# A change to a kernel

A Trainium2 kernel in raw Bass. Each change is traced through the code before it is run; then its result is given, and at the end why.

## The inputs

From the reference program:

~~~python
kernel_name = 'mk_adj_preln_d2_adj_512_d3a94c'
~~~

The reference program's inputs, by name, type and shape:

~~~text
x: float32 [128, 128, 512]
adj: bool [128, 128, 128]
L0_gnn_map_w: float32 [512, 512]
L0_gnn_map_b: float32 [512]
L0_gnn_q_w: float32 [512, 512]
L0_gnn_q_b: float32 [512]
L0_gnn_k_w: float32 [512, 512]
L0_gnn_k_b: float32 [512]
L0_gnn_gcn_map_w: float32 [512, 512]
L0_gnn_gcn_map_b: float32 [512]
L0_gnn_gcn_W: float32 [64, 64]
L1_gnn_Wq: float32 [512, 256]
L1_gnn_Wk: float32 [512, 256]
L1_gnn_Wv: float32 [512, 256]
L1_gnn_Wo: float32 [256, 512]
L1_gnn_bo: float32 [512]
~~~

## The kernel

This version passes the check below. Parts that the changes do not touch are left out, as marked.

~~~python
from contextlib import ExitStack
import numpy as np
import concourse.bass as bass
from concourse import mybir
from concourse.alu_op_type import AluOpType as ALU
ACT = mybir.ActivationFunctionType
AX_X = mybir.AxisListType.X
F32 = mybir.dt.float32
F32R = mybir.dt.float32r
BF16 = mybir.dt.bfloat16
F16 = mybir.dt.float16
I32 = mybir.dt.int32
U8 = mybir.dt.uint8
P = 128
B, D = 128, 512
KT = D // P
QUAD = 4
GROUPS = B // QUAD
DH = 64
H0, H1 = 8, 4
PAIRS0, PAIRS1 = H0 // 2, H1 // 2
INNER = H1 * DH
HB = 4
RING = 20
VW = DH + 2
F16_SCALE = 2.0 ** 14
H_NORM2 = float(D)
EXPONENT_BITS = 0x7F800000
THRESHOLD = 0.1
SCALE = DH ** -0.5
# ... lines 31 to 39 left out
LN_OPS = 5 + 4 * NEWTON
SCALE_STEPS = 6
NORM_OPS = 3 + 4 * NEWTON
BASE = 2
def count(n):
    return BASE + n
# ... lines 46 to 68 left out
    first = count(LN_OPS * (first_graph // 2))
# ... lines 70 to 91 left out
def power_of_two(nc, dve, chain, first, bound2, y, scale, inverse, exponent, least=1e-30):
# ... lines 93 to 96 left out
    nc.vector.tensor_scalar(y, y, F16_SCALE, None, ALU.mult).then_inc(chain, 1)
    dve.wait_ge(chain, first + 3)
    nc.vector.tensor_tensor(scale.bitcast(I32), y.bitcast(I32), exponent, ALU.bitwise_and).then_inc(chain, 1)
    dve.wait_ge(chain, first + 4)
    nc.vector.reciprocal(inverse, scale).then_inc(chain, 1)
    dve.wait_ge(chain, first + 5)
def column_norms(nc, out, ones, squares, kts):
    for kt in range(kts):
        last = nc.tensor.matmul(out, ones, squares[:, kt], start=(kt == 0), stop=(kt == kts - 1))
    return last
def small_constants(nc, consts, sem):
    for n, value in enumerate((-0.5, 1.5, LN_EPS, -1.0)):
        ins = nc.gpsimd.memset(consts[:, n], value)
    ins.then_inc(sem, 1)
def split_products(pe, out, lhs_hi, lhs_lo, rhs_hi, rhs_lo, kts):
    last = None
    n = 0
    for kt in range(kts):
        for a, b in ((lhs_hi, rhs_hi), (lhs_hi, rhs_lo), (lhs_lo, rhs_hi)):
# ... lines 116 to 126 stand in the diff
            return ctx.enter_context(nc.sbuf_tensor(name, shape, dt))
        def bank(name):
            return ctx.enter_context(nc.psum_tensor(name, [P, 512], F32))
        def sem(name):
            return ctx.enter_context(nc.semaphore(name))
        w_hi = {k: sb(f"w{k}_hi", [P, KT, D], F16) for k in "qkmv"}
        w_lo = {k: sb(f"w{k}_lo", [P, KT, D], F16) for k in "qkmv"}
        space = sb("space", [P, 2 * QUAD * 2 * D], F16)[:]
        stage = {k: space[:, n * 2 * KT * D:(n + 1) * 2 * KT * D].bitcast(F32).rearrange("p (k n) -> p k n", k=KT)
# ... lines 136 to 142 stand in the diff
        kb = sb("kb", [P, KT])
        bcols = sb("bcols", [P, 4, KT])
        qk = next_layer["room"]
        q_sb = qk[:, 0:2 * KT * D].rearrange("p (g b n) -> p g b n", g=2, b=KT)
        k_sb = qk[:, 2 * KT * D:4 * KT * D].rearrange("p (g b n) -> p g b n", g=2, b=KT)
        raw = [qk[:, n * KT * D:(n + 1) * KT * D].rearrange("p (k n) -> p k n", k=KT) for n in range(5)]
        raw_mapT, raw_map, raw_q, raw_k, raw_g = raw
        gw_bd = qk[:, 5 * KT * D:5 * KT * D + P]
        gb_rows = qk[:, 5 * KT * D + P:5 * KT * D + P + KT * P].rearrange("p (k n) -> p k n", k=KT)
        stage["m"] = raw_mapT
        h16 = sb("h16", [P, 2, 2 * D], F16)
        n16 = sb("n16", [P, 2, 2 * D], F16)
        xg = next_layer["xg"]
# ... lines 156 to 162 stand in the diff
        ones_col = sb("ones_col", [P, 1])
        nT = space.rearrange("p (g j k n) -> p g j k n", g=2, j=QUAD, k=2 * KT)
        v32 = sb("v32", [P, 2, D])
        v_hi = sb("v_hi", [P, 2, QUAD, H0 * VW], F16)
# ... lines 167 to 174 stand in the diff
        mask = sb("mask", [P, 2, QUAD, P], BF16)
        bound = sb("bound", [P, 2, QUAD])
        negmax = sb("negmax", [P, 2, HB])
        zsum = sb("zsum", [P, 4, HB])
        probs = sb("probs", [P, HB, P])
        cprobs = sb("cprobs", [P, HB, P])
        c16 = sb("c16", [P, 2, 2, HB, P], F16)
        cpT = sb("cpT", [P, 4, 2 * HB, P], F16)
# ... lines 183 to 204 stand in the diff
        cpT_loaded = [sem(f"cpT_loaded{n}") for n in range(2)]
        pj_ready, s_ready, av_ready = pe_sems = [sem(n) for n in ("pj_ready", "s_ready", "av_ready")]
        relu_done, hhi_done, q_done, k_done, sq_done, nhi_done, exp_done, cph_done, vhi_done = act_sems = [
            sem(n) for n in ("relu_done", "hhi_done", "q_done", "k_done", "sq_done", "nhi_done", "exp_done", "cph_done",
                             "vhi_done")]
        bn_done, sum_done, n_done, epi_chain, hlo_done, m_done, v_done, nlo_done, negmax_done, cp_done, cpl_done = dve_sems = [
            sem(n) for n in ("bn_done", "sum_done", "n_done", "epi_chain", "hlo_done", "m_done", "v_done",
                             "nlo_done", "negmax_done", "cp_done", "cpl_done")]
# ... lines 213 to 219 stand in the diff
        block = ctx.enter_context(nc.Block())
        @block.sync
        def _(sp):
            def load_weight(dst, src, loaded):
                sp.dma_start(dst, src.rearrange("(k p) n -> p k n", p=P)).then_inc(loaded, 16)
            def load_graph(g, j):
                if g:
                    sp.wait_ge(relu_done, count(QUAD * (g - 1) + j + 1))
# ... lines 228 to 245 stand in the diff
                sp.wait_ge(hlo_done, count(QUAD * g + j + 1))
                if g >= 2:
                    sp.wait_ge(pj_ready, count(16 * (g - 1)))
# ... lines 249 to 254 left out
            def transpose_p(n):
# ... lines 256 to 258 left out
                sp.dma_start_transpose(cpT[:, n % 4], c16[:, n % 2].rearrange("p s h n -> p (s h n)")).then_inc(
# ... lines 260 to 263 left out
            def store(t, j):
                sp.wait_ge(res_done, count(QUAD * t + j + 1))
                sp.dma_start(x1t[t, j], o_sb[:, j % 2]).then_inc(o_stored[j % 2], 16)
            for j in range(QUAD):
                transpose_h(0, j)
            for j in range(QUAD):
# ... lines 270 to 275 stand in the diff
                load_graph(2, j)
            def group(t):
                proj, ahead = t + 1 < GROUPS, t + 2 < GROUPS
                for u in range(8):
                    if not proj and u == 2:
# ... lines 281 to 283 left out
                        for n in range(QUAD):
                            sp.dma_start(xg[:, n], x1t[0, n]).then_inc(next_layer["x_loaded"][n], 16)
                        sp.wait_ge(s_ready, count(8 * (GROUPS - 1)))
                        for (dst, loaded), w in zip(next_layer["weights"], next_weights):
                            sp.dma_start(dst, w.rearrange("(k p) n -> p k n", p=P)).then_inc(loaded, 16)
# ... lines 289 to 308 left out
        @block.gpsimd
        def _(pool):
# ... lines 311 to 324 stand in the diff
                if t >= 2:
                    pool.wait_ge(negmax_done, count(2 * QUAD * (t - 1)))
                    pool.wait_ge(epi_chain, count(EPI_OPS * 2 * QUAD * (t - 1)))
                nc.gpsimd.tensor_scalar(bound[:, par, :], mask_u8[:, par, :, 0], EXCLUDED, THRESHOLD_SCALED, ALU.mult, ALU.add)
                nc.gpsimd.tensor_scalar(mask[:, par], mask_u8[:, par], NEG0, None, ALU.mult).then_inc(mask_ready, 1)
            def head_norms(g, j):
                pool.wait_ge(sum_done, count(QUAD * g + j + 2))
                n2, r, a, vh = (norm_st[:, n, j:j + 2] for n in range(4))
                minus_half, three_halves = (consts[:, n].rearrange("p (j h) -> p j h", j=2) for n in range(2))
                link = chained(pool, norm_chain, count(NORM_OPS * (2 * g + j // 2)), NORM_OPS)
                link(nc.gpsimd.tensor_scalar(n2, n2, NORM_EPS2, None, ALU.max))
                rsqrt_steps(nc, link, r, n2, vh, a, minus_half, three_halves)
            def normalise(g, j):
                heads = m_sb[:, j].rearrange("p (h c) -> p h c", h=H0)
                pool.wait_ge(norm_chain, count(NORM_OPS * (2 * g + j // 2 + 1)))
                nc.gpsimd.tensor_tensor(heads, heads, norm_st[:, 1, j].unsqueeze(2).to_broadcast([P, H0, DH]),
                                        ALU.mult).then_inc(n_done, 1)
            def v_low(g, j):
                dst, high = (v[:, g % 2, j].rearrange("p (h c) -> p h c", h=H0)[:, :, 0:DH] for v in (v_lo, v_hi))
                pool.wait_ge(vhi_done, count(QUAD * g + j + 1))
                nc.gpsimd.tensor_tensor(dst, v32[:, j % 2].rearrange("p (h c) -> p h c", h=H0), high,
                                        ALU.subtract).then_inc(vlo_done, 1)
            def add_residual(t, j):
                pool.wait_ge(xres_loaded[j % 2], 16 * (2 * t + j // 2 + 1))
                pool.wait_ge(epi_chain, count(EPI_OPS * (8 * t + 2 * j + 2)))
                nc.gpsimd.tensor_tensor(o_sb[:, j % 2], o_sb[:, j % 2], xres[:, j % 2], ALU.add).then_inc(res_done, 1)
# ... lines 351 to 367 stand in the diff
                    if proj and 1 <= u <= QUAD:
                        v_low(t + 1, u - 1)
                    if proj and u in (2, 4):
                        head_norms(t + 1, u - 2)
                        normalise(t + 1, u - 2)
                        normalise(t + 1, u - 1)
# ... lines 374 to 386 left out
        def _(act):
            for s in act_sems:
                act.sem_inc(s, BASE)
            def relu(g, j):
                act.wait_ge(ln_chain, count(LN_OPS * (2 * g + j // 2 + 1)))
                act.wait_ge(hlo_done, count(QUAD * g + j - 1))
                nc.scalar.activation(h32[:, j % 2], xg[:, j], ACT.Relu, bias=ln_st[:, j, 11:12],
                                     scale=ln_st[:, j, 10:11]).then_inc(relu_done, 1)
            def h_high(g, j):
                act.wait_ge(relu_done, count(QUAD * g + j + 1))
# ... lines 397 to 408 stand in the diff
                act.wait_ge(sum_done, count(QUAD * g + j))
                nc.scalar.activation(sq[:], m_sb[:, j], ACT.Square).then_inc(sq_done, 1)
            def n_high(g, j):
                act.wait_ge(n_done, count(QUAD * g + j + 1))
                act.wait_ge(nT_loaded[j % 2], 16 * (2 * g + j // 2))
                nc.scalar.activation(n16[:, j % 2, 0:D], m_sb[:, j], ACT.Copy, scale=F16_SCALE).then_inc(nhi_done, 1)
            def v_high(g, j):
                act.wait_ge(v_done, count(QUAD * g + j + 1))
                dst = v_hi[:, g % 2, j].rearrange("p (h c) -> p h c", h=H0)[:, :, 0:DH]
                nc.scalar.copy(dst, v32[:, j % 2].rearrange("p (h c) -> p h c", h=H0)).then_inc(vhi_done, 1)
            def exps(n):
# ... lines 420 to 423 left out
                for hh in range(HB):
                    i = slot(hh)
                    last = nc.scalar.activation(probs[:, i], probs[:, i], ACT.Exp, bias=negmax[:, u % 2, i:i + 1], scale=-1.0,
                                                accum_out=zsum[:, u % 4, hh:hh + 1])
                last.then_inc(exp_done, 1)
            def p_high(n):
                act.wait_ge(cp_done, count(n + 1))
                act.wait_ge(cpT_loaded[n % 2], 16 * (n // 2))
                nc.scalar.activation(c16[:, n % 2, 0], cprobs[:], ACT.Copy, scale=F16_SCALE).then_inc(cph_done, 1)
# ... lines 433 to 464 stand in the diff
                for u in range(8):
                    n = 8 * t + u
                    if proj and 1 <= u <= QUAD:
                        square(t + 1, u - 1)
                        v_high(t + 1, u - 1)
# ... lines 470 to 484 left out
        def _(dve):
            for s in (*dve_sems, next_layer["bn_done"]):
                dve.sem_inc(s, BASE)
            nc.vector.memset(gb_rows, 0.0).then_inc(prep_zero, 1)
            def stats(g, j):
                dve.wait_ge(x_loaded[j], 16 * (g + 1))
                row_stats(nc, dve, xg[:, j], ln_st[:, j], bn_done, count(2 * (QUAD * g + j)))
            def h_low(g, j):
                dve.wait_ge(hhi_done, count(QUAD * g + j + 1))
# ... lines 494 to 506 stand in the diff
                    dve.wait_ge(n_done, count(QUAD * (g - 1) + j + 1))
                nc.vector.tensor_reduce(norm_st[:, 0, j], sq[:].rearrange("p (h c) -> p h c", h=H0), AX_X,
                                        ALU.add).then_inc(sum_done, 1)
            def n_low(g, j):
                dve.wait_ge(nhi_done, count(QUAD * g + j + 1))
                nc.vector.scalar_tensor_tensor(n16[:, j % 2, D:], m_sb[:, j], F16_SCALE, n16[:, j % 2, 0:D], ALU.mult,
                                               ALU.subtract).then_inc(nlo_done, 1)
# ... lines 514 to 531 left out
            def epilogue(n):
                t, u = divmod(n, 8)
                j, half = u // 2, u % 2
                first = count(EPI_OPS * n)
# ... lines 536 to 538 left out
                nc.vector.scalar_tensor_tensor(den, zsum[:, u % 4], v_den[:], av[:, :, DH], ALU.mult,
                                               ALU.add).then_inc(epi_chain, 1)
                dve.wait_ge(epi_chain, first + 1)
                nc.vector.reciprocal(rec, den).then_inc(epi_chain, 1)
                dve.wait_ge(epi_chain, first + 2)
                if half == 0:
                    dve.wait_ge(o_stored[j % 2], BASE + 16 * (2 * t + j // 2))
# ... lines 546 to 560 stand in the diff
                             w_st[:, n, 3:4], exponent[:], least)
            def weight_low(n, kind):
# ... lines 563 to 621 stand in the diff
                for u in range(8):
                    n = 8 * t + u
                    select_similar(n)
                    if ahead and 3 <= u < 3 + QUAD:
                        h_low(t + 2, u - 3)
                    if proj and 4 <= u:
                        n_low(t + 1, u - 4)
# ... lines 629 to 646 left out
                    if not proj and 2 <= u < 2 + QUAD:
                        j = u - 2
                        dve.wait_ge(next_layer["x_loaded"][j], 16)
# ... lines 650 to 655 left out
        def _(pe):
            for s in pe_sems:
                pe.sem_inc(s, BASE)
            def by_channel(kind, g, b, out):
                cols = slice(b * P, (b + 1) * P)
                split_products(nc.tensor, out, lambda k: w_hi[kind][:, k, cols], lambda k: w_lo[kind][:, k, cols],
                               lambda k: hT[:, g % 2, k, :], lambda k: hT[:, g % 2, KT + k, :], KT).then_inc(pj_ready, 1)
            def by_node(kind, g, j, out):
                cols = slice(j * P, (j + 1) * P)
                split_products(nc.tensor, out, lambda k: hT[:, g % 2, k, cols], lambda k: hT[:, g % 2, KT + k, cols],
# ... lines 666 to 694 stand in the diff
                cols = slice(j * P, (j + 1) * P)
                if u < 2:
                    pe.wait_ge(q_done, count(QUAD * t + 2 * u + 2))
                    pe.wait_ge(k_done, count(QUAD * t + 2 * u + 2))
# ... lines 699 to 702 left out
                for pl in range(2):
                    pr = 2 * half + pl
                    for b in range(2):
                        rows = slice(DH * b, DH * b + DH)
                        nc.tensor.matmul(ps_s[n % 2][:, b, pl * P:(pl + 1) * P], q_sb[rows, t % 2, pr, cols], k_sb[rows, t % 2, pr, cols],
                                         start=True, stop=True)
                for pl in range(2):
                    pr = 2 * half + pl
                    for i, (x_part, y_part) in enumerate(((0, 0), (0, 1), (1, 0))):
                        for b in range(2):
                            rows = slice(DH * b, DH * b + DH)
                            mm = nc.tensor.matmul(ps_c[n % 2][:, b, pl * P:(pl + 1) * P], nT[rows, t % 2, j, KT * x_part + pr],
                                                  nT[rows, t % 2, j, KT * y_part + pr], start=(i == 0), stop=(i == 2))
                mm.then_inc(s_ready, 1)
            def weigh_values(n):
# ... lines 718 to 722 left out
                for hh in range(HB):
                    hd = HB * half + hh
                    for i, (probs_part, v_part) in enumerate(((0, v_hi), (0, v_lo), (1, v_hi))):
# ... lines 726 to 775 stand in the diff
            def group(t):
                proj = t + 1 < GROUPS
                for u in range(8):
                    n = 8 * t + u
                    if proj and u < QUAD:
                        project_m(t + 1, u)
                    elif proj:
# ... lines 783 to 795 left out
def layer1(nc, prepared, x1, adj, bo, out):
    with ExitStack() as ctx:
        def sb(name, shape, dt=F32):
            return ctx.enter_context(nc.sbuf_tensor("l1_" + name, shape, dt))
        def bank(name):
            return ctx.enter_context(nc.psum_tensor("l1_" + name, [P, 512], F32))
        def sem(name):
            return ctx.enter_context(nc.semaphore("l1_" + name))
# ... lines 804 to 806 left out
        squares = {k: sb(f"w{k}_squares", [P, *s], BF16) for k, s in widths.items()}
        w_st = sb("w_st", [P, 4, 4])
        unscale = {k: w_st[:, n, 3:4] for n, k in enumerate("qkvo")}
        exponent = sb("exponent", [P, 1], I32)
        ones = sb("ones", [P, P], BF16)
        raw = {k: dst for k, (dst, _) in zip("qkvo", prepared["weights"])}
        bo_rows = sb("bo_rows", [P, D])
        q_sb = sb("q_sb", [P, 2, PAIRS1, QUAD * P])
        k_sb = sb("k_sb", [P, 2, PAIRS1, QUAD * P])
        v_hi = sb("v_hi", [P, 2, QUAD, INNER], F16)
        v_lo = sb("v_lo", [P, 2, QUAD, INNER], F16)
# ... lines 818 to 829 left out
        probs = sb("probs", [P, HB, P])
# ... lines 831 to 836 left out
        o_sb = sb("o_sb", [P, 2, D])
        ps_s = ctx.enter_context(nc.psum_tensor("l1_ps_s", [P, 2, 512], F32))
        ps_av, ps_o = bank("ps_av"), bank("ps_o")
        ps_pj = [bank("ps_pj0"), bank("ps_pj1")]
# ... lines 841 to 846 left out
        s_consts, prep_hi, prep_lo = sem("s_consts"), sem("prep_hi"), sem("prep_lo")
        squares_done, norm_ready, scale_chain, prep_ones = (
            sem(n) for n in ("squares_done", "norm_ready", "scale_chain", "prep_ones"))
# ... lines 850 to 853 left out
        relu_done, hhi_done, q_done, k_done, vhi_done, exp_done, phi_done, ahi_done = act_sems = [
            sem(n) for n in ("relu_done", "hhi_done", "q_done", "k_done", "vhi_done", "exp_done", "phi_done", "ahi_done")]
# ... lines 856 to 929 left out
            def h_low(i):
                pool.wait_ge(hhi_done, count(i + 1))
                nc.gpsimd.tensor_tensor(h16[:, i % 2, D:], h32[:, i % 2], h16[:, i % 2, 0:D],
                                        ALU.subtract).then_inc(hlo_done, 1)
# ... lines 934 to 961 left out
            def relu(i):
                st = ln_st[:, i % (2 * QUAD)]
                act.wait_ge(ln_chain, count(LN_OPS * (i // 2 + 1)))
                act.wait_ge(hlo_done, count(i - 1))
                nc.scalar.activation(h32[:, i % 2], row(i), ACT.Relu, bias=st[:, 11:12], scale=st[:, 10:11]).then_inc(relu_done, 1)
            def h_high(i):
                act.wait_ge(relu_done, count(i + 1))
                act.wait_ge(hT_loaded[i % 2], 16 * (i // 2))
                nc.scalar.copy(h16[:, i % 2, 0:D], h32[:, i % 2]).then_inc(hhi_done, 1)
# ... lines 971 to 977 left out
            def v_high(i):
                act.wait_ge(vp_ready, count(i + 1))
                if i >= 2 * QUAD:
                    act.wait_ge(av_ready, count(i - 2 * QUAD + 1))
                nc.scalar.copy(v_hi[:, i // QUAD % 2, i % QUAD], ps_pj[1][:, 0:INNER]).then_inc(vhi_done, 1)
# ... lines 983 to 1038 left out
            def stats(i):
                loaded, value = row_loaded(i)
                dve.wait_ge(loaded, value)
                row_stats(nc, dve, row(i), ln_st[:, i % (2 * QUAD)], bn_done, count(2 * i))
            def h_low(i):
                dve.wait_ge(hhi_done, count(i + 1))
                nc.vector.tensor_tensor(h16[:, i % 2, D:], h32[:, i % 2], h16[:, i % 2, 0:D],
                                        ALU.subtract).then_inc(hlo_done, 1)
# ... lines 1047 to 1056 left out
            def normalise(n):
                dve.wait_ge(exp_done, count(n + 1))
                nc.vector.reciprocal(rec[:], zsum[:, n % 2]).then_inc(rec_done, 1)
                dve.wait_ge(rec_done, count(n + 1))
                nc.vector.tensor_tensor(nprobs[:], probs[:], rec[:].unsqueeze(2).to_broadcast([P, HB, P]),
                                        ALU.mult).then_inc(np_done, 1)
# ... lines 1063 to 1141 left out
            def project_v(i):
                g, j = divmod(i, QUAD)
                pe.wait_ge(vlo_done, count(i))
                cols = slice(j * P, (j + 1) * P)
                split_products(nc.tensor, ps_pj[1][:, 0:INNER], lambda k: hT[:, g % 2, k, cols], lambda k: hT[:, g % 2, KT + k, cols],
                               lambda k: w_hi["v"][:, k, :], lambda k: w_lo["v"][:, k, :], KT).then_inc(vp_ready, 1)
# ... lines 1148 to 1209 left out
def build(nc, ap):
    x1 = nc.dram_tensor("x1_scratch", (B, P, D), F32, kind="Internal").ap()
    with ExitStack() as ctx:
        room = ctx.enter_context(nc.sbuf_tensor("room", [P, 2 * KT * D + 2 * KT * 2 * D], F32))
        keys = 4 * KT * D
        spaces = [room[:, keys + n * KT * INNER:keys + (n + 1) * KT * INNER] for n in range(4)]
        prepared = {
# ... lines 1217 to 1223 stand in the diff
            "bn_done": ctx.enter_context(nc.semaphore("l1_bn_done")),
            "ln_chain": ctx.enter_context(nc.semaphore("l1_ln_chain")),
        }
        layer0(nc, prepared, [ap["wq"], ap["wk"], ap["wv"], ap["wo"]], ap["x"], ap["adj"], ap["map_w"], ap["map_wT"], ap["map_b"], ap["q_wT"], ap["q_b"], ap["k_wT"], ap["k_b"],
               ap["gmap_w"], ap["gmap_b"], ap["gcn_WT"], x1)
# ... lines 1229 to 1246 left out
~~~

## The check

Each version is built for the chip and then run in the instruction-level simulator with its race detector on. The run must end, and the outputs must be finite and agree with the reference within bounds. A version can fail by a data race, a semaphore race, a deadlock, NaN or inf, wrong values, a read of memory that it has not written, or a refusal by the build. The simulator fills memory that was never written with NaN and refuses most reads of bytes that still belong to an earlier tile.

## Change 1, to the kernel above

~~~diff
--- before.py
+++ after.py
@@ -116,11 +116,6 @@
             last = pe.matmul(out, a(kt), b(kt), start=(n == 0), stop=(n == 3 * kts - 1))
             n += 1
     return last
-def identity(nc, pool, matrix, s_ident):
-    nc.gpsimd.memset(matrix, 0.0).then_inc(s_ident, 1)
-    pool.wait_ge(s_ident, 1)
-    nc.gpsimd.affine_select(out=matrix, in_=matrix, compare_op=ALU.not_equal, fill=1.0, base=0,
-                            pattern=[[-1, P]], channel_multiplier=1).then_inc(s_ident, 1)
 def layer0(nc, next_layer, next_weights, x, adj, map_w, map_wT, map_b, q_wT, q_b, k_wT, k_b, gmap_w, gmap_b, gcn_WT, x1):
     with ExitStack() as ctx:
         def sb(name, shape, dt=F32):
@@ -136,7 +131,6 @@
                  for n, k in enumerate("qk")}
         hT = sb("hT", [P, 2, 2 * KT, QUAD * P], F16)
         stage["v"] = hT[:, 1].rearrange("p k n -> p (k n)").bitcast(F32).rearrange("p (k n) -> p k n", k=KT)
-        ident = next_layer["ident"]
         mb = sb("mb", [P, D])
         vb = sb("vb", [P, D])
         qb = sb("qb", [P, KT])
@@ -156,7 +150,6 @@
         h32 = sb("h32", [P, 2, D])
         ln_st = next_layer["ln_st"][:, 0:QUAD]
         m_sb = sb("m_sb", [P, QUAD, D])
-        bias_rows = m_sb[:, 0:2]
         sq = sb("sq", [P, D])
         norm_st = sb("norm_st", [P, 4, QUAD, H0])
         consts = sb("consts", [P, 4, 2 * H0])
@@ -167,8 +160,8 @@
         v_lo = sb("v_lo", [P, 2, QUAD, H0 * VW], F16)
         v_den = sb("v_den", [P, 1])
         w_st = sb("w_st", [P, 4, 4])
-        unscale = {k: w_st[:, n, 3:4] for n, k in enumerate("qkvm")}
-        v_scale = w_st[:, 2, 2:4]
+        unscale = {k: w_st[:, n, 3:4] for n, k in enumerate("mvqk")}
+        v_scale = w_st[:, 1, 2:4]
         exponent = sb("exponent", [P, 1], I32)
         ones = sb("ones", [P, P], BF16)
         mask_u8 = sb("mask_u8", [P, 2, QUAD, P], U8)
@@ -183,22 +176,27 @@
         epi_st = sb("epi_st", [P, 2, HB])
         xres = sb("xres", [P, 2, D])
         o_sb = sb("o_sb", [P, 2, D])
-        squares = [t.rearrange("p a n -> p (a n)").bitcast(BF16).rearrange("p (k n) -> p k n", k=KT)
-                   for t in (o_sb[:], m_sb[:, 2:4])]
+        bias_rows = [t[:].rearrange("p h n -> p (h n)") for t in (probs, cprobs)]
+        squares = {k: t.rearrange("p s h n -> p (s h n)").bitcast(BF16).rearrange("p (k n) -> p k n", k=KT)
+                   for k, t in (("m", cpT[:, 0:2]), ("v", cpT[:, 2:4]), ("q", c16[:].rearrange("p a s h n -> p a (s h) n")), ("k", cpT[:, 0:2]))}
         ps_sc = [ctx.enter_context(nc.psum_tensor(f"ps_sc{n}", [P, 2, 512], F32)) for n in range(2)]
         ps_s = [both[:, :, 0:2 * P] for both in ps_sc]
         ps_c = [both[:, :, 2 * P:] for both in ps_sc]
         ps_av = [bank("ps_av0"), bank("ps_av1")]
         ps_pj = [bank("ps_pj0"), bank("ps_pj1")]
-        ps_norm = [ps_av[1][:], ps_sc[1][:, 0], ps_sc[1][:, 1], ps_av[0][:]]
+        ps_norm = {"m": ps_av[0][:], "v": ps_av[1][:], "q": ps_sc[1][:, 0], "k": ps_sc[1][:, 1]}
+        ps_bias = {"q": ps_av[0][:, 0:KT], "k": ps_av[1][:, 0:KT]}
         const_loaded = sem("const_loaded")
         x_loaded = [sem(f"x_loaded{j}") for j in range(QUAD)]
         mapT_loaded, map_loaded, q_loaded, k_loaded, g_loaded = (sem(f"{n}_loaded") for n in ("mapT", "map", "q", "k", "g"))
         mask_loaded = [sem(f"mask_loaded{n}") for n in range(2)]
         xres_loaded = [sem(f"xres_loaded{n}") for n in range(2)]
         o_stored = [sem(f"o_stored{n}") for n in range(2)]
-        s_ident, prep_zero, prep_mm, prep_stage, prep_hi, prep_lo, prep_bias, prep_done = (
-            sem(n) for n in ("s_ident", "prep_zero", "prep_mm", "prep_stage", "prep_hi", "prep_lo", "prep_bias", "prep_done"))
+        s_ident, prep_zero, prep_mm, prep_stage, prep_hi, prep_lo, prep_done = (
+            sem(n) for n in ("s_ident", "prep_zero", "prep_mm", "prep_stage", "prep_hi", "prep_lo", "prep_done"))
+        gw_loaded, vb_chain, vb_ready = sem("gw_loaded"), sem("vb_chain"), sem("vb_ready")
+        bias_chain = {k: sem(f"{k}b_chain") for k in "qk"}
+        bias_ready = {k: sem(f"{k}b_ready") for k in "qk"}
         squares_done, norm_ready, scale_chain = sem("squares_done"), sem("norm_ready"), sem("scale_chain")
         hT_loaded = [sem(f"hT_loaded{n}") for n in range(2)]
         nT_loaded = [sem(f"nT_loaded{n}") for n in range(2)]
@@ -213,7 +211,12 @@
         mask_ready, res_done, ln_chain, norm_chain, vlo_done = pool_sems = [
             sem(n) for n in ("mask_ready", "res_done", "ln_chain", "norm_chain", "vlo_done")]
         EPI_OPS = 3
-        BIAS_STEPS = 1 + 2 * KT + 4
+        def projected(kind, g, n):
+            if g == 0:
+                return count(KT * "mvqk".index(kind) + n + 1)
+            return count(16 * g + {"m": 1, "v": 2, "q": 9, "k": 10}[kind] + 2 * n)
+        def projection_bank(kind, g, n):
+            return ps_pj[(n if g == 0 else "mvqk".index(kind)) % 2]
         adjt = adj.rearrange("(g j) p d -> g p j d", j=QUAD)
         x1t = x1.rearrange("(g j) p d -> g j p d", j=QUAD)
         xrt = x.rearrange("(g j) p d -> g j p d", j=QUAD)
@@ -228,18 +231,21 @@
                 sp.dma_start(xg[:, j], xrt[g, j]).then_inc(x_loaded[j], 16)
             for j in range(QUAD):
                 load_graph(0, j)
+            sp.wait_ge(prep_zero, 2)
+            for n in range(2):
+                sp.dma_start(gw_bd[DH * n:DH * n + DH, DH * n:DH * n + DH], gcn_WT).then_inc(gw_loaded, 16)
+            def load_columns(n, b, loaded):
+                with nc.allow_non_contiguous_dma("512 floats, once"):
+                    sp.dma_start(bcols[:, n, :], b.rearrange("(k p) -> p k", p=P)).then_inc(loaded, 16)
+            load_columns(3, gmap_b, gw_loaded)
+            load_weight(raw_mapT, map_wT, mapT_loaded)
+            load_weight(raw_g, gmap_w, g_loaded)
             load_weight(raw_map, map_w, map_loaded)
             load_weight(raw_q, q_wT, q_loaded)
+            sp.dma_start(mb[:], map_b.partition_broadcast(P)).then_inc(const_loaded, 16)
+            for n, b in enumerate((map_b, q_b, k_b)):
+                load_columns(n, b, const_loaded)
             load_weight(raw_k, k_wT, k_loaded)
-            sp.dma_start(mb[:], map_b.partition_broadcast(P)).then_inc(const_loaded, 16)
-            for n, b in enumerate((map_b, q_b, k_b, gmap_b)):
-                with nc.allow_non_contiguous_dma("512 floats, once"):
-                    sp.dma_start(bcols[:, n, :], b.rearrange("(k p) -> p k", p=P)).then_inc(const_loaded, 16)
-            sp.wait_ge(prep_zero, 2)
-            for n in range(2):
-                sp.dma_start(gw_bd[DH * n:DH * n + DH, DH * n:DH * n + DH], gcn_WT).then_inc(const_loaded, 16)
-            load_weight(raw_g, gmap_w, g_loaded)
-            load_weight(raw_mapT, map_wT, mapT_loaded)
             for n in range(2):
                 sp.dma_start(mask_u8[:, n], adjt[n]).then_inc(mask_loaded[n], 16)
             def transpose_h(g, j):
@@ -270,6 +276,7 @@
                 load_graph(1, j)
             load_residual(0, 0)
             load_residual(0, 1)
+            sp.wait_ge(prep_lo, 3)
             for j in range(QUAD):
                 transpose_n(0, j)
                 transpose_h(1, j)
@@ -311,14 +318,11 @@
             for s in (*pool_sems, *o_stored, next_layer["ln_chain"]):
                 pool.sem_inc(s, BASE)
             nc.gpsimd.memset(gw_bd, 0.0).then_inc(prep_zero, 1)
-            identity(nc, pool, ident[:], s_ident)
-            nc.gpsimd.memset(v_hi[:], 1.0)
-            nc.gpsimd.memset(v_lo[:], 0.0)
             nc.gpsimd.memset(ones[:], 1.0)
+            nc.gpsimd.memset(ones_col[:], 1.0)
             nc.gpsimd.memset(exponent[:], EXPONENT_BITS).then_inc(s_ident, 1)
-            nc.gpsimd.memset(ones_col[:], 1.0)
             small_constants(nc, consts, s_ident)
-            pool.wait_ge(s_ident, 4)
+            pool.wait_ge(s_ident, 2)
             def convert_mask(t):
                 par = t % 2
                 pool.wait_ge(mask_loaded[par], 16 * (t // 2 + 1))
@@ -351,17 +355,18 @@
             def factors(g, j, width):
                 layer_norm_factors(nc, pool, bn_done, ln_chain, QUAD * g + j, width, ln_st, consts)
             factors(0, 0, QUAD)
+            nc.gpsimd.memset(v_hi[:], 1.0).then_inc(s_ident, 1)
+            nc.gpsimd.memset(v_lo[:], 0.0).then_inc(s_ident, 1)
             convert_mask(0)
-            pool.wait_ge(prep_mm, 3 * KT + 2)
-            pool.wait_ge(prep_lo, 4)
+            pool.wait_ge(s_ident, 4)
+            for j in (0, 2):
+                head_norms(0, j)
+                normalise(0, j)
+                normalise(0, j + 1)
             pool.wait_ge(mask_ready, count(1))
             factors(1, 0, QUAD)
             for j in range(QUAD):
                 v_low(0, j)
-                if j % 2:
-                    head_norms(0, j - 1)
-                    normalise(0, j - 1)
-                    normalise(0, j)
             def group(t):
                 proj, ahead = t + 1 < GROUPS, t + 2 < GROUPS
                 for u in range(8):
@@ -397,12 +402,12 @@
                 act.wait_ge(hT_loaded[j % 2], 16 * (2 * g + j // 2))
                 nc.scalar.copy(h16[:, j % 2, 0:D], h32[:, j % 2]).then_inc(hhi_done, 1)
             def q_copy(g, b):
-                act.wait_ge(pj_ready, count(16 * g + 8 + 2 * b + 1))
-                nc.scalar.activation(q_sb[:, g % 2, b], ps_pj[0][:], ACT.Identity, bias=qb[:, b:b + 1],
+                act.wait_ge(pj_ready, projected("q", g, b))
+                nc.scalar.activation(q_sb[:, g % 2, b], projection_bank("q", g, b)[:], ACT.Identity, bias=qb[:, b:b + 1],
                                      scale=unscale["q"]).then_inc(q_done, 1)
             def k_copy(g, b):
-                act.wait_ge(pj_ready, count(16 * g + 8 + 2 * b + 2))
-                nc.scalar.activation(k_sb[:, g % 2, b], ps_pj[1][:], ACT.Identity, bias=kb[:, b:b + 1],
+                act.wait_ge(pj_ready, projected("k", g, b))
+                nc.scalar.activation(k_sb[:, g % 2, b], projection_bank("k", g, b)[:], ACT.Identity, bias=kb[:, b:b + 1],
                                      scale=unscale["k"]).then_inc(k_done, 1)
             def square(g, j):
                 act.wait_ge(m_done, count(QUAD * g + j + 1))
@@ -433,32 +438,51 @@
             def weight_high(n, kind):
                 act.wait_ge(scale_chain, SCALE_STEPS * (n + 1) - 1)
                 nc.scalar.activation(w_hi[kind][:], stage[kind], ACT.Copy, scale=w_st[:, n, 2:3]).then_inc(prep_hi, 1)
-            for n, kind in enumerate(["q"] * KT + ["k"] * KT + ["v"] * KT):
-                if n < QUAD:
-                    relu(0, n)
-                    h_high(0, n)
+            def stage_product(kind, kt):
+                n = KT * "vqk".index(kind) + kt
                 act.wait_ge(prep_mm, n + 1)
-                nc.scalar.activation(stage[kind][:, n % KT, :], ps_pj[n % 2][:], ACT.Copy,
+                nc.scalar.activation(stage[kind][:, kt, :], ps_sc[0][:, n % 2], ACT.Copy,
                                      scale=SCALE if kind == "q" else 1.0).then_inc(prep_stage, 1)
-                if n in (KT - 1, 2 * KT - 1):
-                    act.wait_ge(prep_stage, n + 1)
-                    nc.scalar.activation(squares[n // KT], stage[kind], ACT.Square).then_inc(squares_done, 1)
-                if n == 2 * KT - 1:
-                    weight_high(0, "q")
-            weight_high(1, "k")
-            weight_high(2, "v")
-            weight_high(3, "m")
-            act.wait_ge(prep_bias, BIAS_STEPS)
+            def weight_squares(kind):
+                act.wait_ge(prep_stage, KT * ("vqk".index(kind) + 1))
+                if kind == "k":
+                    act.wait_ge(norm_ready, 1)
+                nc.scalar.activation(squares[kind], stage[kind], ACT.Square).then_inc(squares_done, 1)
+            for j in range(QUAD):
+                relu(0, j)
+                h_high(0, j)
+            weight_high(0, "m")
+            for j in range(KT):
+                stage_product("v", j)
+            weight_squares("v")
+            square(0, 0)
+            weight_high(1, "v")
+            for j in range(KT):
+                if j:
+                    square(0, j)
+                stage_product("q", j)
+            weight_squares("q")
+            act.wait_ge(s_ident, 4)
+            v_high(0, 0)
+            weight_high(2, "q")
+            for j in range(1, QUAD):
+                v_high(0, j)
+            for j in range(KT):
+                n_high(0, j)
+                stage_product("k", j)
+                relu(1, j)
+                h_high(1, j)
+            weight_squares("k")
             act.wait_ge(prep_done, 1)
-            for j in range(QUAD):
-                square(0, j)
-                v_high(0, j)
+            act.wait_ge(bias_ready["q"], 2)
+            q_copy(0, 0)
+            q_copy(0, 1)
+            weight_high(3, "k")
+            q_copy(0, 2)
+            q_copy(0, 3)
+            act.wait_ge(bias_ready["k"], 1)
             for b in range(KT):
-                relu(1, b)
-                h_high(1, b)
-                q_copy(0, b)
                 k_copy(0, b)
-                n_high(0, b)
             exps(0)
             def group(t):
                 proj, ahead = t + 1 < GROUPS, t + 2 < GROUPS
@@ -494,13 +518,13 @@
                 nc.vector.tensor_tensor(h16[:, j % 2, D:], h32[:, j % 2], h16[:, j % 2, 0:D],
                                         ALU.subtract).then_inc(hlo_done, 1)
             def m_copy(g, j):
-                dve.wait_ge(pj_ready, count(16 * g + 2 * j + 1))
-                nc.vector.scalar_tensor_tensor(m_sb[:, j], ps_pj[0][:], unscale["m"], mb[:], ALU.mult,
+                dve.wait_ge(pj_ready, projected("m", g, j))
+                nc.vector.scalar_tensor_tensor(m_sb[:, j], projection_bank("m", g, j)[:], unscale["m"], mb[:], ALU.mult,
                                                ALU.add).then_inc(m_done, 1)
             def v_copy(g, j):
-                dve.wait_ge(pj_ready, count(16 * g + 2 * j + 2))
+                dve.wait_ge(pj_ready, projected("v", g, j))
                 dve.wait_ge(vlo_done, count(QUAD * g + j - 1))
-                nc.vector.tensor_tensor(v32[:, j % 2], ps_pj[1][:], vb[:], ALU.add).then_inc(v_done, 1)
+                nc.vector.tensor_tensor(v32[:, j % 2], projection_bank("v", g, j)[:], vb[:], ALU.add).then_inc(v_done, 1)
             def head_sums(g, j):
                 dve.wait_ge(sq_done, count(QUAD * g + j + 1))
                 if g:
@@ -546,15 +570,16 @@
                 dst = o_sb[:, j % 2, half * HB * DH:(half + 1) * HB * DH].rearrange("p (h c) -> p h c", h=HB)
                 nc.vector.scalar_tensor_tensor(dst, av[:, :, 0:DH], 0.0, rec.unsqueeze(2).to_broadcast([P, HB, DH]),
                                                ALU.max, ALU.mult).then_inc(epi_chain, 1)
-            for j in range(QUAD):
-                stats(0, j)
-            def mapped_bias(row, raw_w, first):
-                nc.vector.tensor_scalar(row, raw_w[:, 0], bcols[:, 0, 0:1], None, ALU.mult).then_inc(prep_bias, 1)
+            def mapped_bias(n, kind, raw_w):
+                chain = bias_chain[kind]
+                row = bias_rows[n]
+                nc.vector.tensor_scalar(row, raw_w[:, 0], bcols[:, 0, 0:1], None, ALU.mult).then_inc(chain, 1)
                 for kt in range(1, KT):
-                    dve.wait_ge(prep_bias, first + kt)
+                    dve.wait_ge(chain, kt)
                     nc.vector.scalar_tensor_tensor(row, raw_w[:, kt], bcols[:, 0, kt:kt + 1], row, ALU.mult,
-                                                   ALU.add).then_inc(prep_bias, 1)
+                                                   ALU.add).then_inc(chain, 1)
             def weight_scale(n, norms, least=1e-30):
+                dve.wait_ge(norm_ready, n + 1)
                 nc.vector.tensor_reduce(w_st[:, n, 0:1], norms, AX_X, ALU.max).then_inc(scale_chain, 1)
                 dve.wait_ge(scale_chain, SCALE_STEPS * n + 1)
                 power_of_two(nc, dve, scale_chain, SCALE_STEPS * n + 1, w_st[:, n, 0:1], w_st[:, n, 1:2], w_st[:, n, 2:3],
@@ -563,59 +588,70 @@
                 dve.wait_ge(prep_hi, n + 1)
                 nc.vector.scalar_tensor_tensor(w_lo[kind][:], stage[kind], w_st[:, n, 2:3], w_hi[kind][:], ALU.mult,
                                                ALU.subtract).then_inc(prep_lo, 1)
-            for n in range(QUAD):
-                h_low(0, n)
-            dve.wait_ge(const_loaded, 16 * 7)
+            for j in range(QUAD):
+                stats(0, j)
+            dve.wait_ge(gw_loaded, 16 * 3)
             dve.wait_ge(prep_zero, 2)
             for b in range(KT):
                 ins = nc.vector.tensor_scalar(gb_rows[:, b], gb_rows[:, b], bcols[:, 3, b:b + 1], None, ALU.add)
-            ins.then_inc(prep_bias, 1)
+            ins.then_inc(vb_chain, 1)
+            dve.wait_ge(mapT_loaded, 16)
+            nc.vector.tensor_tensor(squares["m"], stage["m"], stage["m"], ALU.mult).then_inc(squares_done, 1)
+            h_low(0, 0)
+            h_low(0, 1)
+            dve.wait_ge(s_ident, 1)
+            weight_scale(0, ps_norm["m"])
+            h_low(0, 2)
+            h_low(0, 3)
+            weight_low(0, "m")
+            dve.wait_ge(vb_ready, 1)
+            nc.vector.tensor_copy(vb[:], ps_pj[1][:]).then_inc(vb_chain, 1)
+            dve.wait_ge(vb_chain, 2)
+            nc.vector.scalar_tensor_tensor(sq[:], vb[:], 1.0 / H_NORM2, vb[:], ALU.mult, ALU.mult).then_inc(vb_chain, 1)
+            dve.wait_ge(const_loaded, 16 * 4)
+            m_copy(0, 0)
+            dve.wait_ge(vb_chain, 3)
+            dve.wait_ge(norm_ready, 2)
+            nc.vector.tensor_tensor(sq[:], ps_norm["v"], sq[:], ALU.add).then_inc(vb_chain, 1)
+            dve.wait_ge(vb_chain, 4)
+            m_copy(0, 1)
+            weight_scale(1, sq[:], 1.0)
+            m_copy(0, 2)
+            nc.vector.tensor_scalar(vb[:], vb[:], v_scale[:, 0:1], None, ALU.mult).then_inc(vb_chain, 1)
+            nc.vector.tensor_scalar(v_den[:], v_scale[:, 0:1], F16_SCALE, None, ALU.mult).then_inc(vb_chain, 1)
+            weight_low(1, "v")
+            m_copy(0, 3)
             dve.wait_ge(q_loaded, 16)
-            mapped_bias(bias_rows[:, 0], raw_q, 1)
+            mapped_bias(0, "q", raw_q)
+            head_sums(0, 0)
+            head_sums(0, 1)
+            for j in range(QUAD):
+                stats(1, j)
+            head_sums(0, 2)
+            head_sums(0, 3)
             dve.wait_ge(k_loaded, 16)
-            mapped_bias(bias_rows[:, 1], raw_k, 1 + KT)
-            dve.wait_ge(norm_ready, 1)
-            weight_scale(0, ps_norm[0])
-            weight_low(0, "q")
-            dve.wait_ge(norm_ready, 2)
-            weight_scale(1, ps_norm[1])
-            dve.wait_ge(prep_stage, 3 * KT)
-            nc.vector.tensor_tensor(squares[0], stage["v"], stage["v"], ALU.mult).then_inc(squares_done, 1)
-            dve.wait_ge(mapT_loaded, 16)
-            nc.vector.tensor_tensor(squares[1], stage["m"], stage["m"], ALU.mult).then_inc(squares_done, 1)
-            weight_low(1, "k")
-            dve.wait_ge(prep_mm, 3 * KT + 2)
-            nc.vector.tensor_tensor(qb[:], ps_sc[0][:, 0, 0:KT], bcols[:, 1], ALU.add).then_inc(prep_bias, 1)
-            nc.vector.tensor_tensor(kb[:], ps_sc[0][:, 0, KT:2 * KT], bcols[:, 2], ALU.add).then_inc(prep_bias, 1)
-            dve.wait_ge(prep_bias, BIAS_STEPS - 2)
-            nc.vector.tensor_scalar(qb[:], qb[:], SCALE, None, ALU.mult).then_inc(prep_bias, 1)
-            nc.vector.tensor_copy(vb[:], ps_sc[0][:, 1]).then_inc(prep_bias, 1)
-            dve.wait_ge(prep_bias, BIAS_STEPS)
-            nc.vector.scalar_tensor_tensor(sq[:], vb[:], 1.0 / H_NORM2, vb[:], ALU.mult, ALU.mult).then_inc(prep_bias, 1)
-            dve.wait_ge(prep_bias, BIAS_STEPS + 1)
-            dve.wait_ge(norm_ready, 3)
-            nc.vector.tensor_tensor(sq[:], ps_norm[2], sq[:], ALU.add).then_inc(prep_bias, 1)
-            dve.wait_ge(prep_bias, BIAS_STEPS + 2)
-            weight_scale(2, sq[:], 1.0)
-            weight_low(2, "v")
-            nc.vector.tensor_scalar(vb[:], vb[:], v_scale[:, 0:1], None, ALU.mult).then_inc(prep_bias, 1)
-            dve.wait_ge(norm_ready, 4)
-            weight_scale(3, ps_norm[3])
-            weight_low(3, "m")
-            dve.wait_ge(prep_bias, BIAS_STEPS + 3)
-            dve.wait_ge(prep_lo, 4)
-            nc.vector.tensor_scalar(v_den[:], v_scale[:, 0:1], F16_SCALE, None, ALU.mult)
+            mapped_bias(1, "k", raw_k)
+            dve.wait_ge(s_ident, 3)
+            dve.wait_ge(vb_chain, 6)
             ones_cols = v_hi[:].rearrange("p g j (h c) -> p (g j h) c", c=VW)[:, :, DH:]
             nc.vector.tensor_scalar(ones_cols, ones_cols, v_scale[:, 0:1], None, ALU.mult).then_inc(prep_done, 1)
-            for j in range(QUAD):
-                stats(1, j)
-            for j in range(QUAD):
-                m_copy(0, j)
-                v_copy(0, j)
-                head_sums(0, j)
+            v_copy(0, 0)
+            weight_scale(2, ps_norm["q"])
+            v_copy(0, 1)
+            weight_low(2, "q")
+            v_copy(0, 2)
+            v_copy(0, 3)
+            dve.wait_ge(bias_ready["q"], 1)
+            nc.vector.tensor_tensor(qb[:], ps_bias["q"], bcols[:, 1], ALU.add).then_inc(bias_chain["q"], 1)
+            dve.wait_ge(bias_chain["q"], KT + 1)
+            nc.vector.tensor_scalar(qb[:], qb[:], SCALE, None, ALU.mult).then_inc(bias_ready["q"], 1)
             for b in range(KT):
+                n_low(0, b)
                 h_low(1, b)
-                n_low(0, b)
+            dve.wait_ge(bias_chain["k"], KT + 1)
+            nc.vector.tensor_tensor(kb[:], ps_bias["k"], bcols[:, 2], ALU.add).then_inc(bias_ready["k"], 1)
+            weight_scale(3, ps_norm["k"])
+            weight_low(3, "k")
             row_max(0)
             def group(t):
                 proj, ahead = t + 1 < GROUPS, t + 2 < GROUPS
@@ -666,29 +702,38 @@
                                lambda k: w_hi[kind][:, k, :], lambda k: w_lo[kind][:, k, :], KT).then_inc(pj_ready, 1)
             def project_m(g, j):
                 pe.wait_ge(hT_loaded[j % 2], 16 * (2 * g + j // 2 + 1))
-                if j == 0:
+                if g == 0:
+                    pe.wait_ge(m_done, count(j - 1))
+                elif j == 0:
                     pe.wait_ge(q_done, count(QUAD * g))
+                    pe.wait_ge(k_done, count(QUAD * g - 1))
                 else:
                     pe.wait_ge(m_done, count(QUAD * g + j))
-                by_node("m", g, j, ps_pj[0][:])
+                by_node("m", g, j, projection_bank("m", g, j)[:])
             def project_v(g, j):
-                if j == 0:
+                if g == 0:
+                    pe.wait_ge(*((m_done, count(QUAD - 1 + j)) if j < 2 else (v_done, count(j - 1))))
+                elif j == 0:
                     pe.wait_ge(k_done, count(QUAD * g))
                 else:
                     pe.wait_ge(v_done, count(QUAD * g + j))
-                by_node("v", g, j, ps_pj[1][:])
+                by_node("v", g, j, projection_bank("v", g, j)[:])
             def project_q(g, b):
-                if b == 0:
+                if g == 0:
+                    pe.wait_ge(*((v_done, count(QUAD - 1 + b)) if b < 2 else (q_done, count(b - 1))))
+                elif b == 0:
                     pe.wait_ge(m_done, count(QUAD * g + QUAD))
                 else:
                     pe.wait_ge(q_done, count(QUAD * g + b))
-                by_channel("q", g, b, ps_pj[0][:])
+                by_channel("q", g, b, projection_bank("q", g, b)[:])
             def project_k(g, b):
-                if b == 0:
+                if g == 0:
+                    pe.wait_ge(*((q_done, count(QUAD - 1 + b)) if b < 2 else (k_done, count(b - 1))))
+                elif b == 0:
                     pe.wait_ge(v_done, count(QUAD * g + QUAD))
                 else:
                     pe.wait_ge(k_done, count(QUAD * g + b))
-                by_channel("k", g, b, ps_pj[1][:])
+                by_channel("k", g, b, projection_bank("k", g, b)[:])
             def scores(n):
                 t, u = divmod(n, 8)
                 j, half = u // 2, u % 2
@@ -726,50 +771,68 @@
                         mm = nc.tensor.matmul(ps_av[n % 2][:, hh * P:hh * P + VW], cpT[:, n % 4, HB * probs_part + slot(hh)],
                                               v_part[:, t % 2, j, hd * VW:(hd + 1) * VW], start=(i == 0), stop=(i == 2))
                 mm.then_inc(av_ready, 1)
-            def norms(n, out):
+            def norms(n, kind):
                 pe.wait_ge(squares_done, n + 1)
-                column_norms(nc, out, ones[:], squares[n % 2], KT).then_inc(norm_ready, 1)
-            pe.wait_ge(s_ident, 4)
-            for n in range(3 * KT):
-                if n == KT + 2:
-                    norms(0, ps_norm[0])
-                if n == 0:
-                    pe.wait_ge(map_loaded, 16)
-                    pe.wait_ge(q_loaded, 16)
-                if n == KT:
-                    pe.wait_ge(k_loaded, 16)
-                if n == 2 * KT:
-                    pe.wait_ge(g_loaded, 16)
-                    pe.wait_ge(const_loaded, 16 * 7)
+                column_norms(nc, ps_norm[kind], ones[:], squares[kind], KT).then_inc(norm_ready, 1)
+            def product(kind, kt):
+                n = KT * "vqk".index(kind) + kt
                 if n >= 2:
                     pe.wait_ge(prep_stage, n - 1)
-                out = ps_pj[n % 2]
-                rows = slice((n % KT) * P, (n % KT + 1) * P)
-                if n < 2 * KT:
-                    rhs = raw_q if n < KT else raw_k
-                    for mk in range(KT):
-                        mm = nc.tensor.matmul(out[:], raw_map[:, mk, rows], rhs[:, mk, :], start=(mk == 0), stop=(mk == KT - 1))
-                else:
+                out = ps_sc[0][:, n % 2]
+                rows = slice(kt * P, (kt + 1) * P)
+                if kind == "v":
                     for pr in range(PAIRS0):
                         mm = nc.tensor.matmul(out[:, pr * P:(pr + 1) * P], raw_g[:, pr, rows], gw_bd, start=True, stop=True)
+                else:
+                    rhs = raw_q if kind == "q" else raw_k
+                    for mk in range(KT):
+                        mm = nc.tensor.matmul(out, raw_map[:, mk, rows], rhs[:, mk, :], start=(mk == 0), stop=(mk == KT - 1))
                 mm.then_inc(prep_mm, 1)
-            norms(1, ps_norm[1])
-            pe.wait_ge(prep_bias, 1 + 2 * KT)
-            for n in range(2 * KT):
-                cols = slice((n % KT) * P, (n % KT + 1) * P)
-                mm = nc.tensor.matmul(ps_sc[0][:, 0, n:n + 1], bias_rows[:, n // KT, cols], ones_col[:], start=True, stop=True)
-            mm.then_inc(prep_mm, 1)
+            def bias_columns(n, kind):
+                pe.wait_ge(scale_chain, SCALE_STEPS * n + 1)
+                pe.wait_ge(bias_chain[kind], KT)
+                for kt in range(KT):
+                    mm = nc.tensor.matmul(ps_bias[kind][:, kt:kt + 1], bias_rows[n][:, kt * P:(kt + 1) * P], ones_col[:],
+                                          start=True, stop=True)
+                mm.then_inc(bias_ready["q"] if kind == "q" else bias_chain["k"], 1)
+            pe.wait_ge(s_ident, 2)
+            norms(0, "m")
+            pe.wait_ge(g_loaded, 16)
+            pe.wait_ge(gw_loaded, 16 * 3)
+            for kt in range(KT):
+                product("v", kt)
+            pe.wait_ge(vb_chain, 1)
             for pr in range(PAIRS0):
-                mm = nc.tensor.matmul(ps_sc[0][:, 1, pr * P:(pr + 1) * P], gb_rows[:, pr, :], gw_bd, start=True, stop=True)
-            mm.then_inc(prep_mm, 1)
-            norms(2, ps_norm[2])
-            norms(3, ps_norm[3])
+                mm = nc.tensor.matmul(ps_pj[1][:, pr * P:(pr + 1) * P], gb_rows[:, pr, :], gw_bd, start=True, stop=True)
+            mm.then_inc(vb_ready, 1)
+            pe.wait_ge(prep_lo, 1)
+            project_m(0, 0)
+            norms(1, "v")
+            pe.wait_ge(vb_chain, 2)
+            for j in range(1, QUAD):
+                project_m(0, j)
+            pe.wait_ge(map_loaded, 16)
+            pe.wait_ge(q_loaded, 16)
+            for kt in range(KT):
+                product("q", kt)
+            bias_columns(0, "q")
+            pe.wait_ge(prep_lo, 2)
+            pe.wait_ge(vb_chain, 5)
+            project_v(0, 0)
+            norms(2, "q")
+            for j in range(1, QUAD):
+                project_v(0, j)
+            pe.wait_ge(k_loaded, 16)
+            for kt in range(KT):
+                product("k", kt)
+            bias_columns(1, "k")
+            pe.wait_ge(prep_lo, 3)
+            project_q(0, 0)
+            norms(3, "k")
+            for b in range(1, KT):
+                project_q(0, b)
             pe.wait_ge(prep_lo, 4)
-            for j in range(QUAD):
-                project_m(0, j)
-                project_v(0, j)
             for b in range(KT):
-                project_q(0, b)
                 project_k(0, b)
             pe.wait_ge(prep_done, 1)
             scores(0)
@@ -1217,7 +1280,6 @@
             "room": room,
             "weights": [(spaces[n].rearrange("p (k n) -> p k n", k=k), ctx.enter_context(nc.semaphore(f"l1_w{n}_loaded")))
                         for n, k in enumerate((KT, KT, KT, PAIRS1))],
-            "ident": ctx.enter_context(nc.sbuf_tensor("ident", [P, P], F32)),
             "xg": ctx.enter_context(nc.sbuf_tensor("xg", [P, QUAD, D], F32)),
             "ln_st": ctx.enter_context(nc.sbuf_tensor("ln_st", [P, 2 * QUAD, 12], F32)),
             "x_loaded": [ctx.enter_context(nc.semaphore(f"l1_first_loaded{j}")) for j in range(QUAD)],
~~~

### Trace

1. Hunks in order.
   - `identity` and `ident` go.
   - `bias_rows` moves from `m_sb` to `probs`/`cprobs`.
   - Weight order becomes "mvqk" in `unscale` and `v_scale`.
   - `squares` moves to `cpT`/`c16`; `ps_norm` is remapped and `ps_bias` added.
   - `prep_bias` is split into `gw_loaded`, `vb_chain`, `vb_ready`, `bias_chain`, `bias_ready`.
   - `projected` and `projection_bank` are added.
   - SP loads are reordered, with `prep_lo` 3 before `transpose_n`.
   - Pool memsets of `v_hi`/`v_lo` come later; head norms precede `factors(1, ...)`.
   - The ACT, DVE and PE prologues are interleaved, and graph 0 alternates both `ps_pj` banks.
   - The dictionary entry `"ident"` goes.

2. Shapes of the aliases. `cpT[:, 0:2]` holds 2*8*128 = 2048 two-byte elements and `c16` holds 2*2*4*128 = 2048, both equal to KT*D. `probs` holds 4*128 = 512 = D. `squares["m"]` and `squares["k"]` share `cpT[:, 0:2]`, and the second write waits `act.wait_ge(norm_ready, 1)`, after the matmuls that read the first. These fit. Whether layer 1 still names `ident` is in lines left out.

3. Does the new projection numbering match PE? For graph 0 PE issues m0..m3, v0..v3, q0..q3, k0..k3. `projected` gives m0 = count(1), v0 = count(5), q0 = count(9), k3 = count(16). Later graphs give 16g+2j+1, 16g+2j+2, 16g+9+2b and 16g+10+2b, as the removed lines had. The numbers agree.

4. Does a projection overwrite an unread bank?
   - m2 goes to bank 0 and waits `m_done` count(1), the copy of m0.
   - m1 goes to bank 1, where the `gb_rows` product lay; PE waits `vb_chain` 2, the `tensor_copy` out of `ps_pj[1]`.
   - v0 waits `m_done` count(3), m2's copy, and v1 count(4).
   - q0 waits `v_done` count(3), and k0 waits `q_done` count(3).
   - At graph 1, m0 waits `k_done` count(3), which is k2's copy in bank 0; v0 waits count(4), k3 in bank 1.
   
   Each reader is ordered first.

5. The other banks. `product` alternates `ps_sc[0][:, n % 2]` and waits `prep_stage` n-1: n = 2 waits 1, n = 11 waits 10. The q bias columns reuse `ps_av[0]` after `scale_chain` 1, the reduce of the m norms. The k columns reuse `ps_av[1]` after `scale_chain` 7; the DVE add reading `ps_norm["v"]` is waited for by `vb_chain` 4 before that reduce. Both close.

6. Staging memory. `stage["q"]` is the first half of `space`, which is `nT[:, 0]`; SP's `prep_lo` 3 stands before `transpose_n(0, j)` and follows q's `weight_low`. `stage["v"]` is `hT[:, 1]`, freed at `prep_lo` 2 and written by `transpose_h(1, j)` after 3. `q_sb[:, 0]` covers `raw_mapT`, read last before `prep_lo` 1. `k_sb[:, 0]` covers `raw_q`, whose PE and DVE readers come before `project_k`. These hold.

7. Semaphores. `s_ident` is raised only by Pool: exponent 1, constants 2, `v_hi` 3, `v_lo` 4. `gw_loaded` is waited at 48 for three DMAs and `const_loaded` at 64 for four, so only full sums are used. `bias_chain["k"]` gets KT from DVE, then one from PE after PE's wait for KT. `vb_chain` is raised by DVE alone: rows 1, copy 2, square 3, sum 4, scaled `vb` 5, `v_den` 6.

8. Does the interleaving deadlock? DVE stops at `vb_ready`; PE needs `prep_stage` 2 for v's last product; ACT reaches that after `weight_high(0, "m")`, which needs `scale_chain` 5, already raised by DVE. DVE stops at `norm_ready` 2; PE needs `squares_done` 2 from `weight_squares("v")`, which precedes `square(0, 0)` on ACT. `v_copy(0, 2)` needs `vlo_done` count(1); Pool reaches `v_low(0, 0)` after DVE's `head_sums` and `stats(1, j)`, which precede it. `n_high(0, 2)` needs `transpose_n(0, 0)`, behind `prep_lo` 3 and `n_low(0, 0)`, both free of it. No cycle shows.

9. The shared scratch `sq`. DVE uses it for the v bound:
   `nc.vector.scalar_tensor_tensor(sq[:], vb[:], 1.0 / H_NORM2, ...)` → `vb_chain` 3;
   then `m_copy(0, 0)` → `m_done` count(1) = 3;
   then waits on `vb_chain` 3 and `norm_ready` 2, and
   `nc.vector.tensor_tensor(sq[:], ps_norm["v"], sq[:], ALU.add)` → 4;
   then `m_copy(0, 1)`, then `weight_scale(1, sq[:], 1.0)`, whose `tensor_reduce` reads `sq`.
   
   Does ACT stay off `sq` until that reduce? ACT runs `weight_squares("v")`, `square(0, 0)`, `weight_high(1, "v")`. `square` has `act.wait_ge(m_done, count(QUAD * g + j + 1))`, here 3, and `act.wait_ge(sum_done, count(QUAD * g + j))`, here count(0) = 2, which is only the base value. Then it writes `nc.scalar.activation(sq[:], m_sb[:, j], ACT.Square)`.

10. Could an earlier ACT wait supply the missing order? Before `square(0, 0)` ACT waits `scale_chain` 5 (kind m), `prep_mm` up to 4 and `prep_stage` 4, all preceding the sum into `sq`. The wait that would cover the reduce, `scale_chain` 11 in `weight_high(1, "v")`, comes after `square(0, 0)`. The first DVE write is covered, since `m_copy(0, 0)` follows it on the in-order DVE queue. The add and the reduce are not: both follow the increment that releases ACT. The Trainium skill's architecture page states that engines run in parallel and meet only through semaphores. So ACT's write to all 512 columns of `sq` is concurrent with a DVE read-modify-write and a DVE read.

11. How near are they in time? Once m0 is copied, `square(0, 0)` can start if ACT has finished `weight_squares("v")`, while DVE's add still needs `norm_ready` 2, which PE produces after `project_m(0, 0)`. Overlap or a swap is likely. Either way no chain of waits links them, so a detector that works on ordering sees it on any schedule. The removed code had `square(0, j)` after `prep_done`, which DVE raised after this use of `sq`.

12. Remaining places. `row_max(0)` follows waits on `bias_ready["q"]` and `bias_chain["k"]` KT + 1, so PE has read both bias rows by then. `v_high` waits `s_ident` 4 before writing `v_hi`, and the ones columns lie at DH and beyond, apart from it. `vb` is scaled at 5 and read by `v_copy` after `vb_chain` 6. These close.

13. Weighing: the printed lines show no build refusal and no cycle. The unordered ACT write of `sq` in `square(0, 0)`, against DVE's add and reduce, is met in the prologue on every schedule, before any output exists. A wrong v scale could follow from it but comes later. The forecast is a data race on `sq`.

Verdict before the run: it fails with a data race (chance of passing: 4 in 100).

### Result

The version failed with a data race.

~~~text
RaceCondition: Single-core race (core 0)
READ(sq) without proper synchronization with prior op WRITE(sq) which is Activation instruction #15, but this READ is only synchronized with Activation instructions through #14.
Prior Instruction I-6654 : ACT Activation wait:S[sum_done]>=2 out=[dt.float32@sq_set:[[512, 128], [1, 512]]] in=[dt.float32@m_sb_set:[[2048, 128], [1, 512]], 0, 1, 0] func=ActivationFunctionType.Square  update:S[sq_done]++1
Current Instruction I-11595 : DVE TensorTensor wait:S[norm_ready]>=2 out=[dt.float32@sq_set:[[512, 128], [1, 512]]] in=[dt.float32@ps_av1_set:[[512, 128], [1, 512]], dt.float32@sq_set:[[512, 128], [1, 512]]] op=AluOpType.add  update:S[vb_chain]++1
~~~

## Trying a fix

Steps 9 and 10 found it. The message's write is `square(0, 0)`, Activation instruction #15, printed with its wait for `sum_done` 2; its read is DVE's add at `norm_ready` 2, synchronized only through #14. The square must follow `weight_high(1, "v")`, whose `scale_chain` 11 covers both add and reduce.

~~~diff
--- before.py
+++ after.py
@@ -456,9 +456,7 @@
                 stage_product("v", j)
             weight_squares("v")
-            square(0, 0)
             weight_high(1, "v")
             for j in range(KT):
-                if j:
-                    square(0, j)
+                square(0, j)
                 stage_product("q", j)
             weight_squares("q")
~~~

The wait for `scale_chain` 11 follows the reduce at 7, so all four squares come after the v bound. DVE reaches 11 through `norm_ready` 2, `m_copy(0, 1)` and the scale steps, none of which needs a square; `head_sums(0, 0)` comes later, so no cycle appears. No count changes. The remaining risk is a second fault elsewhere in the reordered prologue, hidden by this early stop; the printed waits show none. Chance of passing: 82 in 100.

The patched version passed the check.

The run confirms that the order closes the race on `sq` and that the prologue still ends; the patched version was not run on a chip. The patch cures the fault by order alone and adds no wait. The word "must" above is too strict: a wait for `scale_chain` 7, which the reduce raises, in front of `square(0, 0)` would order it too. It gives up one overlap of the change: `square(0, 0)` no longer stands ahead of `weight_high(1, "v")`. The two edits are one move, tested together. No printed place shows the same slip.

## Why change 1 failed

A buffer borrowed in steps belongs to the borrower until its last read, so the next writer needs a wait that this read precedes. `m_done` at 3 is raised between the borrower's accesses, and `sum_done` at count(0) is only the starting value.

Before the change, `square(0, j)` stood behind `prep_done`, which DVE raised after its last use of `sq` for the v bound.

A chip would be exposed too: the architecture page of the Trainium skill calls unsynced concurrent access to one memory a real hazard. Squares of `m_sb` could then enter the v scale. Not run on a chip.

The trace in hindsight. The forecast was right. Steps 9 and 10 decided it and hold. Recounted, the wait in `weight_high(1, "v")` is 6*(1+1)-1 = 11, and the reduce raises 6*1+1 = 7.

One detail of step 1 is false: `gw_loaded` is no part of `prep_bias`, since it counts three DMAs (two of `gcn_WT`, one of `gmap_b`) that `const_loaded` counted before, and `vb_ready` takes the place of an increment of `prep_mm`. The forecast does not rest on it.

Step 11's "Overlap or a swap is likely" was a guess about timing; the message shows the Square counted as prior to the add. The pass of the patched version settles the doubts about deadlock and the other aliases in steps 2 to 8, for the simulator.

To carry over. When a prologue is interleaved across engines, list every scratch buffer borrowed during it and check that the next engine's writer is ordered after the borrower's last access, by its own wait or by an earlier one on its queue, and not just after an increment issued between the borrower's accesses; a wait at a semaphore's starting value orders nothing.
